# A change to a kernel

A Trainium2 kernel in raw Bass. Each change is traced through the code before it is run; then its result is given, and at the end why.

## The inputs

From the reference program:

~~~python
kernel_name = 'mk_audio_tower_d1_tok_audfeat4096_r4_b67b80'
~~~

The reference program's inputs, by name, type and shape:

~~~text
x: float32 [32, 256, 256]
L0_tok_W_proj: float32 [1024, 1024]
L0_tok_b_proj: float32 [1024]
L0_tok_ln_g: float32 [1024]
L0_tok_ln_b: float32 [1024]
L0_tok_W_wgen: float32 [1024, 40]
L0_tok_b_wgen: float32 [40]
L0_tok_W_ff: float32 [1024, 1024]
L0_tok_b_ff: float32 [1024]
L0_attn_w_qkv: float32 [1536, 1024]
L0_attn_b_qkv: float32 [1536]
L0_attn_w_o: float32 [1024, 512]
L0_attn_b_o: float32 [1024]
L0_ffn_up: float32 [16, 64, 256]
L0_ffn_down: float32 [16, 256, 64]
L0_ffn_perm: int32 [1024]
~~~

## The kernel

This version passes the check below. Parts that the changes do not touch are left out, as marked.

~~~python
import concourse.bass as bass
from concourse import mybir
from contextlib import ExitStack
BATCH, FRAMES, CHANNELS, STRIDE = 32, 256, 256, 4
SEQ = FRAMES // STRIDE
D = CHANNELS * STRIDE
TOKENS = BATCH * SEQ
P = 128
KB = D // P
N = 512
CH = TOKENS // N
TILES = N // P
TAPS, CONV_HEADS = 5, 8
LOGITS = TAPS * CONV_HEADS
# ... lines 15 to 17 left out
FF_HEADS, FF_IN, FF_MID = 16, 64, 256
FFB = 2 * FF_MID // P
# ... lines 20 to 25 left out
UNITS = TILES * CONV_HEADS
def audio_tower(nc, x_t, w_proj, w_ff, w_gen, w_qkv_t, w_o_t, up, down, vecs, perm, *outs):
# ... lines 28 to 34 left out
    band_s = nc.dram_tensor("band_s", [UNITS * BAND], F32, kind="Internal").ap()
    ctx = ExitStack()
    with ctx:
        base = (nc.sbuf_base + 63) // 64 * 64
        def place(name, shape, dt, at):
            return nc.alloc_sbuf_tensor_at(name, shape, dt, offset=base + at)
        def sem(name):
            return ctx.enter_context(nc.semaphore(name))
        KIB = 1024
        R1, R2, CONST = 0, 64 * KIB, 128 * KIB
        STAGE = CONST + 7 * KIB
        LNT = STAGE + 8 * KIB
        E = LNT + 10 * KIB
# ... lines 48 to 71 left out
        wp_h = place("wp_h", [P, KB, D], F32R, R1)
        wp_l = place("wp_l", [P, KB, D], F32R, R1 + 32 * KIB)
        xa_h = place("xa_h", [P, KB, N], F32R, E)
        xa_l = place("xa_l", [P, KB, N], F32R, E + 16 * KIB)
        xs = place("xs", [P, KB, N], F32, R2)
        ho = place("ho", [P, KB, N], F32, R2 + 16 * KIB)
        zero = place("zero", [P, UNITS * BAND // P], F32, E + 32 * KIB)
        mean_t = place("mean_t", [P, N], F32, E + 52 * KIB)
        db0 = place("db0", [P, KB, N], F32, R2 + 32 * KIB)
        band0 = place("band0", [P, UNITS, P], F32, R2 + 32 * KIB)
        yb0 = place("yb0", [P, KB, N], F32, R2 + 48 * KIB)
        wf_h = place("wf_h", [P, KB, D], F32R, R2)
        wf_l = place("wf_l", [P, KB, D], F32R, R2 + 32 * KIB)
        db = place("db", [P, KB, N], F32, R1)
        yb = place("yb", [P, KB, N], F32, R1 + 16 * KIB)
        cv_h = place("cv_h", [P, KB, N], F32R, R1 + 32 * KIB)
        cv_l = place("cv_l", [P, KB, N], F32R, R1 + 48 * KIB)
# ... lines 89 to 99 left out
        fo = [place(f"fo{i}", [P, N], F32, at)
              for i, at in enumerate((E + 50 * KIB, E + 52 * KIB, LNT + 2 * KIB, LNT + 4 * KIB))]
        sq0 = place("sq0", [P, 2, N], F32, E + 32 * KIB)
        d3 = place("d3", [P, KB, N], F32, R1 + 16 * KIB)
        dc = place("dc", [P, KB, N], F32, R1)
        v_h = place("v_h", [P, TILES, PART], F32R, R1 + 16 * KIB)
        v_l = place("v_l", [P, TILES, PART], F32R, R1 + 24 * KIB)
        wk_h = place("wk_h", [P, KB, PART], F32R, R1 + 32 * KIB)
        wk_l = place("wk_l", [P, KB, PART], F32R, R1 + 48 * KIB)
        wv_h = place("wv_h", [P, KB, PART], F32R, R2)
        wv_l = place("wv_l", [P, KB, PART], F32R, R2 + 16 * KIB)
        wq_h = place("wq_h", [P, KB, PART], F32R, R2 + 32 * KIB)
        wq_l = place("wq_l", [P, KB, PART], F32R, R2 + 48 * KIB)
# ... lines 113 to 118 left out
        pt_l = place("pt_l", [P, 2, N], F32R, E + 48 * KIB)
        vo = place("vo", [P, N], F32, E + 52 * KIB)
        wo_h = place("wo_h", [P, PAIRS, D], F32R, R2)
        wo_l = place("wo_l", [P, PAIRS, D], F32R, R2 + 16 * KIB)
        vs_h = place("vs_h", [P, PAIRS, N], F32R, R1)
        vs_l = place("vs_l", [P, PAIRS, N], F32R, R1 + 8 * KIB)
# ... lines 125 to 139 stand in the diff
        rtd = place("rtd", [P, N], F32, E + 50 * KIB)
        bank = [ctx.enter_context(nc.psum_tensor(f"bank{i}", [P, N], F32)) for i in range(8)]
        LN_BANK = 6
        const_ld = sem("const_ld")
        masks_ok = sem("masks_ok")
        stage_ld = [sem(f"stage_ld{i}") for i in range(4)]
        w_hi = sem("w_hi")
        w_lo_v = sem("w_lo_v")
        w_lo_g = sem("w_lo_g")
        wg_ok = sem("wg_ok")
        zero_ok, band_zeroed = sem("zero_ok"), sem("band_zeroed")
        a_ld = [sem(f"a_ld{k}") for k in range(KB)]
        a_hi, a_lo, a_used, a_mm, a_ev = (sem(s) for s in ("a_hi", "a_lo", "a_used", "a_mm", "a_ev"))
        a_st = [sem(f"a_st{g}") for g in range(2)]
        ln_pool, ln_mean, ln_d, ln_sq, ln_var, ln_std, ln_rstd = (
            sem(s) for s in ("ln_pool", "ln_mean", "ln_d", "ln_sq", "ln_var", "ln_std", "ln_rstd"))
        st_copied, mean_st, rstd_st = sem("st_copied"), sem("mean_st"), sem("rstd_st")
        b_ld, y_cent = sem("b_ld"), sem("y_cent")
        y_scaled, y_b, yr_hi, yr_lo, yr_used, lg_ev, lgt_mm = (
            sem(s) for s in ("y_scaled", "y_b", "yr_hi", "yr_lo", "yr_used", "lg_ev", "lgt_mm"))
        sm5, exp5, skewed = (sem(s) for s in ("sm5", "exp5", "skewed"))
        band_ld = [sem(f"band_ld{i}") for i in range(2)]
        yt_mm, at_mm, yt_hi, ar_hi, yt_lo, ar_lo = (
            sem(s) for s in ("yt_mm", "at_mm", "yt_hi", "ar_hi", "yt_lo", "ar_lo"))
        cv_mm, cv_hi, cv_lo, ff_mm, ff_ev, ff_add = (
            sem(s) for s in ("cv_mm", "cv_hi", "cv_lo", "ff_mm", "ff_ev", "ff_add"))
        res_ld = [sem(f"res_ld{i}") for i in range(2)]
        fo_st = [sem(f"fo_st{i}") for i in range(4)]
        c_ld, xc_sc, xc_hi, xc_lo, xc_used = (sem(s) for s in ("c_ld", "xc_sc", "xc_hi", "xc_lo", "xc_used"))
        v_mm, v_hi, v_lo, qk_mm, qk_hi, qk_lo = (
            sem(s) for s in ("v_mm", "v_hi", "v_lo", "qk_mm", "qk_hi", "qk_lo"))
        s_mm, s_masked, s_max, s_sub, s_exp, s_sum, s_rec, s_norm = (
            sem(s) for s in ("s_mm", "s_masked", "s_max", "s_sub", "s_exp", "s_sum", "s_rec", "s_norm"))
        pt_mm, pt_hi, pt_lo, pv_mm, vo_ev, vo_st = (
            sem(s) for s in ("pt_mm", "pt_hi", "pt_lo", "pv_mm", "vo_ev", "vo_st"))
        vs_ld, vs_hi, vs_lo, vs_used, o_mm, o_ev = (
            sem(s) for s in ("vs_ld", "vs_hi", "vs_lo", "vs_used", "o_mm", "o_ev"))
        o_ld = [[sem(f"o_ld{i}{g}") for g in range(2)] for i in range(2)]
# ... lines 178 to 185 stand in the diff
                    e.wait_ge(s, c * per + k)
            else:
                e.wait_ge(s, c * per + k)
        def chunks(e, first, last, body):
            body(first)
# ... lines 191 to 198 left out
        def weight_units():
            units = []
            for half in range(2):
                for k in range(KB):
                    cols = slice(half * N, half * N + N)
                    units.append((w_proj[k * P:(k + 1) * P, cols], wp_h[:, k, cols], wp_l[:, k, cols], "v"))
            for half in range(2):
                for k in range(KB):
                    cols = slice(half * N, half * N + N)
                    units.append((w_ff[k * P:(k + 1) * P, cols], wf_h[:, k, cols], wf_l[:, k, cols], "g"))
            for k in range(KB):
                units.append((w_qkv_t[k * P:(k + 1) * P, 2 * PART:3 * PART], wv_h[:, k, :], wv_l[:, k, :], "v"))
            for k in range(KB):
                for col, h, l, who in ((0, wq_h, wq_l, "g" if k < 4 else "v"), (1, wk_h, wk_l, "v")):
                    units.append((w_qkv_t[k * P:(k + 1) * P, col * PART:(col + 1) * PART],
                                  h[:, k, :], l[:, k, :], who))
            for half in range(2):
                for k in range(PAIRS):
                    cols = slice(half * N, half * N + N)
                    units.append((w_o_t[k * P:(k + 1) * P, cols], wo_h[:, k, cols], wo_l[:, k, cols], "g"))
            for head in range(0, FF_HEADS, 4):
                src = down[head:head + 4].rearrange("h (b p) d -> p h b d", p=P)
                sl = slice(2 * head, 2 * head + 8)
# ... lines 222 to 228 stand in the diff
        lo_before = [[sum(1 for u in units[:n] if u[3] == who) for n in range(len(units) + 1)] for who in "vg"]
        def wait_units(e, upto):
            if lo_before[0][upto]:
                e.wait_ge(w_lo_v, lo_before[0][upto])
            if lo_before[1][upto]:
                e.wait_ge(w_lo_g, lo_before[1][upto])
        def unit_load(e, u):
            if u >= 4:
                who = 0 if units[u - 4][3] == "v" else 1
                e.wait_ge((w_lo_v, w_lo_g)[who], lo_before[who][u - 3])
            src = units[u][0]
            if U_DN <= u < U_UP:
                for i in range(4):
                    e.dma_start(stage[:, u % 4, i * P:(i + 1) * P].rearrange("p (b d) -> p b d", b=2),
                                src[:, i]).then_inc(stage_ld[u % 4], 16)
            else:
                dst = stage[:, u % 4, :]
                if u >= U_UP:
                    for i in range(2):
                        for s in range(2):
                            e.dma_start(stage[64 * s:64 * s + 64, u % 4, i * FF_MID:(i + 1) * FF_MID],
                                        up[4 * (u - U_UP) + 2 * i + s]).then_inc(stage_ld[u % 4], 16)
                else:
                    e.dma_start(dst, src).then_inc(stage_ld[u % 4], 16)
        def slot_count(u):
            return sum(16 * (4 if v >= U_DN else 1) for v in range(u % 4, u + 1, 4))
        def unit_views(u):
            st = stage[:, u % 4, :]
# ... lines 257 to 263 stand in the diff
                h, l = (t.rearrange("p (a s b) (c d) -> p a s b c d", a=2, s=2, c=2)[:, :, s, :, s, :]
                        for t in (units[u][1], units[u][2]))
                out_views.append((v4[:, :, s], h, l))
            return out_views
        def unit_hi(act, u):
            act.wait_ge(stage_ld[u % 4], slot_count(u))
            for i, (st, h, _) in enumerate(unit_views(u)):
                ins = act.activation(h, st, ACT.Copy)
            ins.then_inc(w_hi, 1)
        def unit_lo(e, u):
            e.wait_ge(w_hi, u + 1)
            e.wait_ge(stage_ld[u % 4], slot_count(u))
            s = w_lo_v if units[u][3] == "v" else w_lo_g
            for i, (st, h, l) in enumerate(unit_views(u)):
                ins = e.tensor_tensor(l, st, h.bitcast(F32), ALU.subtract)
            ins.then_inc(s, 1)
        def split3(pe, o, w_hl, x_hl, start, stop):
            (wh, wl), (xh, xl) = w_hl, x_hl
            pe.matmul(o, wh, xh, start=start, stop=False)
            pe.matmul(o, wh, xl, start=False, stop=False)
            return pe.matmul(o, wl, xh, start=False, stop=stop)
# ... lines 285 to 293 left out
        def ln_center_dve(v, L, k, src, dst):
            if k == 0:
                since(v, ln_mean, L, 1, 1)
            v.tensor_tensor(dst, src, bank[LN_BANK][:, :], ALU.subtract).then_inc(ln_d, 1)
# ... lines 298 to 302 left out
        def squares(L):
            return sq0 if isinstance(L, int) and L == CH else sq
# ... lines 305 to 330 left out
        def stat_copy_act(act, L, S):
# ... lines 332 to 334 left out
            act.activation(mean_t[:, :], bank[LN_BANK][:, :], ACT.Copy).then_inc(st_copied, 1)
        def stat_center(e, L, S, k, src):
# ... lines 337 to 340 left out
            e.tensor_tensor(sq[:, k % 2, :], src, mean_t[:, :], ALU.subtract).then_inc(ln_d, 1)
# ... lines 342 to 347 left out
        def stat_var_pe(pe, L, S, b=LN_BANK):
            since(pe, ln_pool, L, 14, 14)
            since(pe, st_copied, S, 1, 1)
            for t in range(TILES):
                tokens = vacc[:, :].rearrange("q (p t) -> q t p", t=TILES)[:, t, :]
                mm = pe.matmul(bank[b][:, t:t + 1], tokens, mean_w[:, 0:1],
                               start=True, stop=True)
            mm.then_inc(ln_var, 1)
# ... lines 356 to 365 left out
        def _(sp):
# ... lines 367 to 393 left out
            def b_load(n):
# ... lines 395 to 404 left out
                dst = db0 if n == 0 else db
                sp.dma_start(dst[:, :, :], h0_s[n]).then_inc(b_ld, 16)
                sp.dma_start(mt[:, :], stat_s[n, 0].partition_broadcast(P)).then_inc(b_ld, 16)
                sp.dma_start(rt[:, :], stat_s[n, 1].partition_broadcast(P)).then_inc(b_ld, 16)
            def band_skew(n):
# ... lines 410 to 414 left out
                dst = band_s.rearrange("(u n) -> u n", u=UNITS)[:, 0:P * (P + 1)]
                dst = dst.rearrange("u (t n) -> t u n", t=P)[:, :, 0:TAPS]
                sp.dma_start(dst, wk5[:, :, :]).then_inc(skewed, 16)
            def band_load(n):
# ... lines 419 to 423 left out
                src = band_s.rearrange("(u n) -> u n", u=UNITS)[:, TAPS - 1:TAPS - 1 + P * P]
                src = src.rearrange("u (p n) -> p u n", p=P)
                dst = band0 if n == 0 else band
                for i in range(2):
                    part = slice(i * UNITS // 2, (i + 1) * UNITS // 2)
                    sp.dma_start(dst[:, part, :], src[:, part, :]).then_inc(band_ld[i], 16)
# ... lines 430 to 496 left out
            def h2_load(c):
                if c == 0:
                    sp.wait_ge(qk_mm, 8 * CH)
                elif c == 1:
                    sp.wait_ge(pv_mm, 8 * CH)
# ... lines 502 to 531 left out
            def d_stat_load(n):
                sp.wait_ge(mean_st, 16 * (CH + n + 1))
                sp.wait_ge(rstd_st, 16 * (CH + n + 1))
                if n > 0:
                    sp.wait_ge(xd_sc, 8 * n)
                sp.dma_start(mtd[:, :], stat_s[CH + n, 0].partition_broadcast(P)).then_inc(d_ld, 16)
                sp.dma_start(rtd[:, :], stat_s[CH + n, 1].partition_broadcast(P)).then_inc(d_ld, 16)
# ... lines 539 to 558 left out
            sp.wait_ge(d_st, 16 * KB * CH)
        @block.gpsimd
        def _(g):
# ... lines 562 to 566 left out
            for s in range(P // SEQ):
                part = slice(s * SEQ, (s + 1) * SEQ)
# ... lines 569 to 600 left out
            for u in range(U_FF, U_V):
                unit_lo(g, u)
# ... lines 603 to 620 left out
            for u in range(U_V, U_O):
                if units[u][3] == "g":
                    unit_lo(g, u)
            with g.Fori(1, CH) as n:
# ... lines 625 to 627 left out
                for k in range(KB):
                    g.tensor_tensor(dc[:, k, :], dc[:, k, :], rstd[:, :], ALU.mult).then_inc(xc_sc, 1)
            g.wait_ge(v_mm, 4 * CH)
            for u in range(U_O, U_DN):
                unit_lo(g, u)
            g.wait_ge(qk_mm, 8 * CH)
            g.memset(dn_h[:, :, :].bitcast(F32), 0.0).then_inc(dn_zero, 1)
            g.memset(dn_l[:, :, :].bitcast(F32), 0.0).then_inc(dn_zero, 1)
# ... lines 636 to 641 stand in the diff
                    stat_sum_pool(g, 2 * CH + c, k, lambda i: h2[c % 2][:, i, :])
            def gather(n, ks=range(KB)):
                for half in range(2):
                    g.wait_ge(o_st[n % 2][half], 16 * (n // 2 + 1))
                if n == 1:
                    g.wait_ge(o_mm, 8 * CH)
                    g.wait_ge(g_ld, 16 * KB)
                if n >= 2:
                    g.wait_ge(d_st, 16 * KB * (n - 1))
                for k in ks:
                    g.indirect_dma_start(out=hg[:, hg_block(n) + k, :], out_offset=None, in_=h2_s[n],
                                         in_offset=bass.IndirectOffsetOnAxis(ap=rows[:, k:k + 1], axis=0))\
                     .then_inc(g_ld, 16)
            def scatter(c, k):
                g.wait_ge(d_ev, 8 * c + k + 1)
                g.indirect_dma_start(out=outs[c],
                                     out_offset=bass.IndirectOffsetOnAxis(ap=rows[:, k:k + 1], axis=0),
                                     in_=hg[:, hg_block(c) + k, :], in_offset=None).then_inc(d_st, 16)
            g.wait_ge(const_ld, 32)
            o_sum(0)
            for c in range(1, CH):
                if c == 2:
                    gather(0, range(4))
                if c == 3:
                    g.wait_ge(g_ld, 64)
                    gather(0, range(4, KB))
# ... lines 668 to 678 stand in the diff
                    gather(c + 1)
                for a in range(KB + 1):
                    if c == 0:
                        for k in STAT_AT.get(a, ()):
                            if k > 0:
# ... lines 684 to 689 left out
            g.wait_ge(d_st, 16 * KB * CH)
        @block.scalar
        def _(act):
            act.dma_start(wg_raw[:, :, :], w_gen.rearrange("(k p) n -> p k n", p=P)).then_inc(wg_ok, 16)
            def a_high(c, k):
                since(act, a_ld[k], c, 16, 16)
                released(act, c - 1, k, KB, a_used, a_mm)
                act.activation(xa_h[:, k, :], xs[:, k, :], ACT.Copy).then_inc(a_hi, 1)
# ... lines 698 to 703 left out
            act.activation(wg[:, :, 0, :], wg_raw[:, :, :], ACT.Copy).then_inc(wg_ok, 1)
# ... lines 705 to 711 left out
            def a_step(c):
                if not (isinstance(c, int) and c == 0):
# ... lines 714 to 717 left out
                if not (isinstance(c, int) and c == 0):
# ... lines 719 to 729 left out
            def y_base(n, k):
# ... lines 731 to 733 left out
                src, dst = (db0, yb0) if isinstance(n, int) and n == 0 else (db, yb)
                act.activation(dst[:, k, :], src[:, k, :], ACT.Identity,
                               bias=vec[:, LN_B + k:LN_B + k + 1]).then_inc(y_b, 1)
            def y_high(n, k):
                since(act, yr_used, n, 8, k - 1)
                src = db0 if isinstance(n, int) and n == 0 else db
                act.activation(yr_h[:, k % 2, :], src[:, k, :], ACT.Identity,
# ... lines 741 to 749 left out
            def turn_evac(n, h):
                since(act, yt_mm, n, 8, h + 1)
                since(act, cv_mm, n, 8, h - 1)
                act.activation(yt_h[:, h % 2, :], bank[YT_BANK + h % 2][:, :], ACT.Copy).then_inc(yt_hi, 1)
                since(act, at_mm, n, 8, h + 1)
                act.activation(ar_h[:, h % 2, :], bank[AT_BANK + h % 2][:, :], ACT.Copy).then_inc(ar_hi, 1)
            def conv_high(n, h):
                since(act, cv_mm, n, 8, h + 1)
                act.activation(cv_h[:, h, :], bank[CV_BANK + h % 2][:, :], ACT.Copy).then_inc(cv_hi, 1)
# ... lines 759 to 807 left out
            def xc_high(n, k):
                since(act, xc_sc, n, 8, k + 1)
                released(act, n - 1, k, KB, xc_used, qk_mm)
                act.activation(xc_h[:, k, :], dc[:, k, :], ACT.Copy).then_inc(xc_hi, 1)
# ... lines 812 to 858 left out
            def c_pt(c, m, banks=PT_BANK):
                for j in range(2):
                    since(act, pt_mm, c, 8, 2 * m + j + 1)
                    since(act, pv_mm, c, 8, 2 * m + j - 1)
                    act.activation(pt_h[:, j, :], bank[banks[j]][:, :], ACT.Copy).then_inc(pt_hi, 1)
            def c_vals(c, m):
                for j in range(2):
                    rowsj = slice(HEAD * j, HEAD * j + HEAD)
                    since(act, pv_mm, c, 8, 2 * m + j + 1)
# ... lines 868 to 873 left out
            def c_values(c, ts):
                for t in ts:
                    since(act, v_mm, c, 4, t + 1)
                    since(act, pv_mm, c - 1, 8, 8)
                    act.activation(v_h[:, t, :], bank[t][:, :], ACT.Copy).then_inc(v_hi, 1)
            def vs_high(c, ks):
                for k in ks:
                    since(act, vs_ld, c, 16, 16)
                    released(act, c - 1, k, PAIRS, vs_used, o_mm)
                    src = vs0 if c == 0 else vs
                    act.activation(vs_h[:, k, :], src[:, k, :], ACT.Copy).then_inc(vs_hi, 1)
# ... lines 885 to 888 left out
            def c_step(c, ahead):
                later = not (isinstance(c, int) and c == 0)
# ... lines 891 to 924 left out
                if not ahead:
                    act.wait_ge(dn_zero, 2)
                    for u in range(U_DN, U_UP):
                        unit_hi(act, u)
                c_pt(c, 3, PT_BANK if ahead else PT_LAST[1])
                if not ahead:
                    c_vals(c, 3)
            chunks(act, 0, CH - 1, lambda c: c_step(c, True))
            c_step(CH - 1, False)
# ... lines 934 to 940 stand in the diff
                    if c == 1:
                        act.wait_ge(vo_st, 64 * CH)
                    stat_copy_act(act, L, CH + c - 1)
                    for k in range(KB):
                        stat_square_act(act, L, k)
# ... lines 946 to 956 left out
                if c == 1:
                    for u in range(U_UP, U_END):
                        unit_hi(act, u)
            def gelus(c, a):
                for i in range(FFB):
                    since(act, up_mm, c, 32, 4 * a + i + 1)
                    since(act, g_lo, c, 32, 4 * a + i - 3)
                    act.activation(gt[:, i, :], bank[i][:, :], ACT.Gelu).then_inc(gelu_ok, 1)
                    since(act, gelu_ok, c, 32, 4 * a + i + 1)
                    since(act, g_used, c, 32, 4 * a + i - 3)
                    act.activation(g_h[:, i, :], gt[:, i, :], ACT.Copy).then_inc(g_hi, 1)
            def d_step(c, ahead):
                first = isinstance(c, int) and c == 0
# ... lines 970 to 985 left out
        def _(v):
            def a_low(c, k):
                since(v, a_hi, c, 8, k + 1)
                v.tensor_tensor(xa_l[:, k, :], xs[:, k, :], xa_h[:, k, :].bitcast(F32),
                                ALU.subtract).then_inc(a_lo, 1)
            for k in range(KB):
                unit_lo(v, U_PROJ + k)
                a_low(0, k)
            for k in range(KB):
                unit_lo(v, U_PROJ + KB + k)
            v.wait_ge(wg_ok, 17)
            v.tensor_tensor(wg[:, :, 1, :], wg_raw[:, :, :], wg[:, :, 0, :].bitcast(F32), ALU.subtract).then_inc(wg_ok, 1)
# ... lines 998 to 1007 left out
            def y_center(n, k):
                if k == 0:
                    since(v, b_ld, n, 48, 48)
                t = db0 if isinstance(n, int) and n == 0 else db
                v.tensor_tensor(t[:, k, :], t[:, k, :], mt[:, :], ALU.subtract).then_inc(y_cent, 1)
            def y_scale(n, k):
                since(v, y_cent, n, 8, k + 1)
                t = db0 if isinstance(n, int) and n == 0 else db
                v.scalar_tensor_tensor(out=t[:, k, :], in0=t[:, k, :], scalar=vec[:, LN_G + k:LN_G + k + 1],
                                       in1=rt[:, :], op0=ALU.mult, op1=ALU.mult).then_inc(y_scaled, 1)
# ... lines 1018 to 1022 left out
            def y_low(n, k):
                since(v, y_b, n, 8, k + 1)
                since(v, yr_hi, n, 8, k + 1)
                src = yb0 if isinstance(n, int) and n == 0 else yb
                v.tensor_tensor(yr_l[:, k % 2, :], src[:, k, :], yr_h[:, k % 2, :].bitcast(F32),
                                ALU.subtract).then_inc(yr_lo, 1)
            def gates(n):
# ... lines 1030 to 1038 left out
                v.tensor_tensor(lg5[:, :, :], lg5[:, :, :], mx5[:, :].unsqueeze(2).to_broadcast(per),
                                ALU.subtract).then_inc(sm5, 1)
# ... lines 1041 to 1044 left out
                v.tensor_tensor(wk5[:, :, :], lg5[:, :, :], valid[:, :].unsqueeze(1).to_broadcast(per),
                                ALU.mult).then_inc(sm5, 1)
                since(v, sm5, n, 7, 6)
                v.tensor_tensor(wk5[:, :, :], wk5[:, :, :], su5[:, :].unsqueeze(2).to_broadcast(per),
                                ALU.mult).then_inc(sm5, 1)
            def turn_low(n, h):
                since(v, yt_hi, n, 8, h + 1)
                v.tensor_tensor(yt_l[:, h % 2, :], bank[YT_BANK + h % 2][:, :],
                                yt_h[:, h % 2, :].bitcast(F32), ALU.subtract).then_inc(yt_lo, 1)
                since(v, ar_hi, n, 8, h + 1)
                v.tensor_tensor(ar_l[:, h % 2, :], bank[AT_BANK + h % 2][:, :],
                                ar_h[:, h % 2, :].bitcast(F32), ALU.subtract).then_inc(ar_lo, 1)
            def conv_low(n, h):
                since(v, cv_hi, n, 8, h + 1)
                v.tensor_tensor(cv_l[:, h, :], bank[CV_BANK + h % 2][:, :],
                                cv_h[:, h, :].bitcast(F32), ALU.subtract).then_inc(cv_lo, 1)
# ... lines 1061 to 1075 left out
            def center_last(k):
                v.tensor_tensor(d3[:, k, :], ho[:, k, :], mean_t[:, :], ALU.subtract).then_inc(ln_d, 1)
# ... lines 1078 to 1104 left out
            def c_scale_first():
                ln_rstd_dve(v, CH)
                v.wait_ge(ln_sq, 8 * CH + 8)
                for k in range(KB):
                    v.tensor_tensor(dc[:, k, :], dc[:, k, :], rstd[:, :], ALU.mult).then_inc(xc_sc, 1)
            def xc_low(n, k):
                since(v, xc_hi, n, 8, k + 1)
                since(v, xc_sc, n, 8, k + 1)
                v.tensor_tensor(xc_l[:, k, :], dc[:, k, :], xc_h[:, k, :].bitcast(F32),
                                ALU.subtract).then_inc(xc_lo, 1)
            def c_qk(c, m):
                for i, b0 in ((0, B_Q), (1, B_K)):
                    since(v, qk_hi, c, 8, 2 * m + i + 1)
                    v.scalar_tensor_tensor(out=qk_l[:, i, :], in0=bank[i][:, :],
                                           scalar=vec[:, b0 + m:b0 + m + 1], in1=qk_h[:, i, :].bitcast(F32),
                                           op0=ALU.add, op1=ALU.subtract).then_inc(qk_lo, 1)
            def c_softmax_in(c, m):
                for j in range(2):
# ... lines 1123 to 1127 left out
                    v.copy_predicated(view, masked[:, :].unsqueeze(1).to_broadcast([P, TILES, P]),
                                      negs[:, :].unsqueeze(1).to_broadcast([P, TILES, P])).then_inc(s_masked, 1)
# ... lines 1130 to 1133 left out
                    v.tensor_tensor(pr[:, j, :].rearrange("p (t n) -> p t n", t=TILES), view,
                                    smax[:, j, :].unsqueeze(2).to_broadcast([P, TILES, P]),
                                    ALU.subtract).then_inc(s_sub, 1)
            def c_softmax_out(c, m):
                for j in range(2):
# ... lines 1139 to 1145 left out
                    v.tensor_tensor(view, view, ssum[:, j, :].unsqueeze(2).to_broadcast([P, TILES, P]),
                                    ALU.mult).then_inc(s_norm, 1)
            def c_pt(c, m, banks=PT_BANK):
                for j in range(2):
                    since(v, pt_hi, c, 8, 2 * m + j + 1)
                    v.tensor_tensor(pt_l[:, j, :], bank[banks[j]][:, :], pt_h[:, j, :].bitcast(F32),
                                    ALU.subtract).then_inc(pt_lo, 1)
# ... lines 1153 to 1156 left out
            for u in range(U_V, U_V + 16):
                if units[u][3] == "v":
                    unit_lo(v, u)
            def c_values(c, ts):
                for t in ts:
                    since(v, v_hi, c, 4, t + 1)
                    v.tensor_tensor(v_l[:, t, :], bank[t][:, :], v_h[:, t, :].bitcast(F32),
                                    ALU.subtract).then_inc(v_lo, 1)
            c_values(0, range(TILES))
            for u in range(U_V + 16, U_O):
                if units[u][3] == "v":
                    unit_lo(v, u)
            c_qk(0, 0)
            def o_low(c, ks):
                for k in ks:
                    since(v, vs_hi, c, 4, k + 1)
                    src = vs0 if c == 0 else vs
                    v.tensor_tensor(vs_l[:, k, :], src[:, k, :], vs_h[:, k, :].bitcast(F32),
                                    ALU.subtract).then_inc(vs_lo, 1)
            def c_step(c, ahead):
                later = not (isinstance(c, int) and c == 0)
# ... lines 1178 to 1208 left out
            def o_evac(c, ms):
                for m in ms:
                    v.wait_ge(o_ld[c % 2][m // 4], 16 * (c // 2 + 1))
                    v.wait_ge(o_mm, 8 * c + m + 1)
# ... lines 1213 to 1223 left out
            def d_prep(n, ks):
                for k in ks:
                    if k == 0 and isinstance(n, int) and n == 0:
                        v.wait_ge(g_ld, 64)
                        v.wait_ge(d_ld, 32)
                    elif k == 0:
                        since(v, g_ld, n, 16 * KB, 16 * KB)
# ... lines 1231 to 1251 stand in the diff
                o_evac(c, A_GROUPS[0])
                for k in range(4, KB) if c > 0 else ():
                    o_center(c - 1, [k])
                    if c == CH - 1:
                        d_prep(0, [k - 4])
# ... lines 1257 to 1267 left out
                    stat_recip_dve(v, 2 * CH + c - 1)
            def d_add(c, a):
                since(v, g_used, c, 32, 4 * a + 4)
                if isinstance(c, int):
                    dst, src = hg[:, hg_block(c) + a, :], bank[4 + a % 2][:, :]
# ... lines 1273 to 1278 stand in the diff
                    for i in range(FFB):
                        since(v, g_hi, c, 32, 4 * a + i + 1)
                        v.tensor_tensor(g_l[:, i, :], gt[:, i, :], g_h[:, i, :].bitcast(F32),
                                        ALU.subtract).then_inc(g_lo, 1)
                    if a >= 1:
# ... lines 1284 to 1289 left out
                            xd_low(0, k)
                        d_prep(0, [k + 2 for k in XD_FIRST.get(a, ()) if k + 2 < KB])
                        if a == 0:
                            stat_recip_dve(v, 3 * CH - 2)
                    if ahead:
                        d_prep(c + 1, XD_PREP.get(a, ()))
# ... lines 1296 to 1302 stand in the diff
            chunks(v, 0, CH - 1, lambda c: d_step(c, True))
            d_step(CH - 1, False)
            d_add(CH - 1, KB - 1)
        @block.tensor
        def _(pe):
            def a_group(c, g, k):
                ms = A_GROUPS[g]
                if k == 0:
                    since(pe, a_ev, c - 1, 8, ms[-1] + 1)
                    if g == 2 and isinstance(c, int) and c == CH - 1:
# ... lines 1313 to 1317 left out
                if isinstance(c, int) and c == 0 and g < 2:
                    wait_units(pe, U_PROJ + KB * g + k + 1)
                for m in ms:
                    cols = slice(m * P, (m + 1) * P)
                    mm = split3(pe, bank[m][:, :], (wp_h[:, k, cols], wp_l[:, k, cols]),
                                (xa_h[:, k, :], xa_l[:, k, :]), k == 0, k == KB - 1)
                    if k == KB - 1:
                        mm.then_inc(a_mm, 1)
                if g == 2 and k < KB - 1:
                    mm.then_inc(a_used, 1)
            def a_step(c):
                later = not (isinstance(c, int) and c == 0)
                for g in range(3):
                    for k in range(KB):
                        a_group(c, g, k)
                        if later and (g, k) == (0, 2):
                            if isinstance(c, int):
# ... lines 1335 to 1343 left out
            def gate_block(n, k):
                since(pe, yr_lo, n, 8, k + 1)
                if k == 0:
                    if isinstance(n, int) and n < 2:
# ... lines 1348 to 1350 left out
                for whole in (True, False) if k == 0 else (False, True):
                    if whole:
                        mm = pe.matmul(bank[7][0:2 * LOGITS, :], wg[:, k, :, :], yr_h[:, k % 2, :],
                                       start=k == 0, stop=k == KB - 1)
                    else:
                        mm = pe.matmul(bank[7][0:LOGITS, :], wg[:, k, 0, :], yr_l[:, k % 2, :],
                                       start=False, stop=False)
                mm.then_inc(yr_used, 1)
            def gate_turn(n):
                for t in range(TILES):
                    mm = pe.matmul(bank[gate_turn_bank(n)][:, t * LOGITS:(t + 1) * LOGITS],
                                   lg[:, t * P:(t + 1) * P], fold[0:2 * LOGITS, :], start=True, stop=True)
                mm.then_inc(lgt_mm, 1)
            def turn(n, h):
                first = isinstance(n, int) and n == 0
# ... lines 1366 to 1376 left out
                for t in range(TILES):
                    mm = pe.transpose(bank[YT_BANK + h % 2][:, t * P:(t + 1) * P], y[:, h, t * P:(t + 1) * P],
                                      ident[:, :])
                mm.then_inc(yt_mm, 1)
# ... lines 1381 to 1384 left out
                for t in range(TILES):
                    mm = pe.transpose(bank[AT_BANK + h % 2][:, t * P:(t + 1) * P], b[:, h * TILES + t, :],
                                      ident[:, :])
                mm.then_inc(at_mm, 1)
            def conv(n, h):
# ... lines 1390 to 1395 left out
                for t in range(TILES):
                    cols = slice(t * P, (t + 1) * P)
                    mm = split3(pe, bank[CV_BANK + h % 2][:, cols], (yt_h[:, h % 2, cols], yt_l[:, h % 2, cols]),
                                (ar_h[:, h % 2, cols], ar_l[:, h % 2, cols]), True, True)
                mm.then_inc(cv_mm, 1)
            def ff_group(c, g, k):
# ... lines 1402 to 1406 left out
                for m in ms:
                    cols = slice(m * P, (m + 1) * P)
                    mm = split3(pe, bank[m][:, :], (wf_h[:, k, cols], wf_l[:, k, cols]),
                                (cv_h[:, k, :], cv_l[:, k, :]), k == 0, k == KB - 1)
                    if k == KB - 1:
                        mm.then_inc(ff_mm, 1)
# ... lines 1413 to 1473 left out
            def c_values(c, ts, beside=None):
# ... lines 1475 to 1480 left out
                for k in range(KB):
# ... lines 1482 to 1486 left out
                    for t in ts:
                        cols = slice(t * P, (t + 1) * P)
                        mm = split3(pe, bank[t][:, :], (xc_h[:, k, cols], xc_l[:, k, cols]),
                                    (wv_h[:, k, :], wv_l[:, k, :]), k == 0, k == KB - 1)
                        if k == KB - 1:
                            mm.then_inc(v_mm, 1)
            def c_qk(c, m, beside=None):
# ... lines 1494 to 1498 left out
                cols = slice(m * P, (m + 1) * P)
                for k in range(KB):
# ... lines 1501 to 1504 left out
                    for i, (wh, wl) in enumerate(((wq_h, wq_l), (wk_h, wk_l))):
                        mm = split3(pe, bank[i][:, :], (wh[:, k, cols], wl[:, k, cols]),
                                    (xc_h[:, k, :], xc_l[:, k, :]), k == 0, k == KB - 1)
                        if k == KB - 1:
                            mm.then_inc(qk_mm, 1)
                    if m == PAIRS - 1 and k < KB - 1:
                        mm.then_inc(xc_used, 1)
                    if beside and k == 3:
                        beside()
            def c_scores(c, m):
                since(pe, qk_lo, c, 8, 2 * m + 2)
                for j in range(2):
                    since(pe, s_sub, c, 8, 2 * m + j - 1)
                    r = slice(HEAD * j, HEAD * j + HEAD)
                    for t in range(TILES):
                        cols = slice(t * P, (t + 1) * P)
                        mm = split3(pe, bank[4 + j][:, cols], (qk_h[r, 0, cols], qk_l[r, 0, cols]),
                                    (qk_h[r, 1, cols], qk_l[r, 1, cols]), True, True)
                    mm.then_inc(s_mm, 1)
            def c_turn(c, m, banks=PT_BANK):
                for j in range(2):
# ... lines 1526 to 1529 left out
                    for t in range(TILES):
                        cols = slice(t * P, (t + 1) * P)
                        mm = pe.transpose(bank[banks[j]][:, cols], pr[:, j, cols], ident[:, :])
                    mm.then_inc(pt_mm, 1)
            def c_mix(c, m, js=(0, 1)):
                for j in js:
# ... lines 1536 to 1538 left out
                    for t in range(TILES):
                        cols = slice(t * P, (t + 1) * P)
                        pair = slice(m * P, (m + 1) * P)
                        mm = split3(pe, bank[7][:, cols], (v_h[:, t, pair], v_l[:, t, pair]),
                                    (pt_h[:, j, cols], pt_l[:, j, cols]), True, True)
                    mm.then_inc(pv_mm, 1)
            def c_step(c, ahead):
                later = not (isinstance(c, int) and c == 0)
# ... lines 1547 to 1575 left out
            def o_group(c, g, k):
# ... lines 1577 to 1587 left out
                for m in ms:
                    cols = slice(m * P, (m + 1) * P)
                    mm = split3(pe, bank[m][:, :], (wo_h[:, k, cols], wo_l[:, k, cols]),
                                (vs_h[:, k, :], vs_l[:, k, :]), k == 0, k == PAIRS - 1)
                    if k == PAIRS - 1:
                        mm.then_inc(o_mm, 1)
                if g == 2 and k < PAIRS - 1:
                    mm.then_inc(vs_used, 1)
# ... lines 1596 to 1616 left out
                            stat_mean_pe(pe, 2 * CH + c - 1)
                        if c > 0 and (g, k) == (2, 3):
                            pe.wait_ge(o_ev, 8 * c + VAR_BANK + 1)
                            stat_var_pe(pe, 2 * CH + c - 1, CH + c - 1, VAR_BANK)
            def ff_up(c, a, i):
                j, blk = i // 2, i % 2
# ... lines 1623 to 1632 stand in the diff
                if i == 0:
                    since(pe, d_ev, c, 8, a - 1)
                mm = split3(pe, bank[4 + a % 2][:, :], (dn_h[:, FFB * a + i, :], dn_l[:, FFB * a + i, :]),
                            (g_h[:, i, :], g_l[:, i, :]), i == 0, i == FFB - 1)
                mm.then_inc(g_used, 1)
            def d_step(c, ahead):
                for a in range(KB):
                    for i in range(FFB):
                        if a + 1 < KB:
                            ff_up(c, a + 1, i)
                        elif ahead:
                            ff_up(c + 1, 0, i)
                        ff_down(c, a, i)
                    if isinstance(c, int) and c == 0 and a == 1:
                        stat_mean_pe(pe, 3 * CH - 1)
# ... lines 1648 to 1654 stand in the diff
                ff_up(0, 0, i)
            pe.wait_ge(o_ev, 8 * CH)
            chunks(pe, 0, CH - 1, lambda c: d_step(c, True))
            d_step(CH - 1, False)
A_GROUPS = [(0, 1, 2), (3, 4, 5), (6, 7)]
YT_BANK, AT_BANK, CV_BANK = 0, 2, 4
GATES_AT = [{0: (0,), 1: (1, 2), 2: (3, 4), 3: (5, 6), 4: (7,)}, {4: (0, 1), 5: (2, 3), 6: (4, 5), 7: (6, 7)}]
TURN_AFTER = [6, 8]
PT_BANK, PT_LAST = (2, 3), ((6, 3), (6, 7))
SUM_SPLIT = 5
VAR_BANK = 3
XD_PREP = {3: (0, 1), 4: (2, 3), 5: (4, 5), 6: (6, 7)}
# ... lines 1667 to 1672 stand in the diff
    return 0 if isinstance(n, int) and n == 0 else 7
def kernel(**inputs):
    import numpy as np
    import concourse.bacc as bacc
    from concourse.bass_utils import run_bass_kernel_spmd
    a = {k: np.asarray(v) for k, v in inputs.items()}
    def cols(v):
        return v.reshape(-1, P).T
    arrays = {
# ... lines 1682 to 1689 left out
        "vecs": np.concatenate([cols(a["L0_tok_b_proj"]), cols(a["L0_tok_ln_g"]), cols(a["L0_tok_ln_b"]),
                                cols(a["L0_tok_b_ff"]), cols(a["L0_attn_b_o"]), cols(a["L0_attn_b_qkv"]),
                                cols(np.pad(a["L0_tok_b_wgen"], (0, P - LOGITS)))], axis=1),
        "perm": cols(a["L0_ffn_perm"]),
# ... lines 1694 to 1696 left out
    for name, v in arrays.items():
        v = np.ascontiguousarray(v)
        given[name] = v
        args.append(nc.dram_tensor(name, v.shape, mybir.dt.from_np(v.dtype), kind="ExternalInput").ap())
    for c in range(CH):
        args.append(nc.dram_tensor(f"out_{c}", (D, N), mybir.dt.float32, kind="ExternalOutput").ap())
# ... lines 1703 to 1706 left out
~~~

## The check

Each version is built for the chip and then run in the instruction-level simulator with its race detector on. The run must end, and the outputs must be finite and agree with the reference within bounds. A version can fail by a data race, a semaphore race, a deadlock, NaN or inf, wrong values, a read of memory that it has not written, or a refusal by the build. The simulator fills memory that was never written with NaN and refuses most reads of bytes that still belong to an earlier tile.

## Change 1, to the kernel above

~~~diff
--- before.py
+++ after.py
@@ -125,15 +125,16 @@
         vs = place("vs", [P, PAIRS, N], F32, E + 16 * KIB)
         vs0 = place("vs0", [P, PAIRS, N], F32, LNT)
         h2 = [place(f"h2_{i}", [P, KB, N], F32, E + 32 * i * KIB) for i in range(2)]
-        up_h = place("up_h", [P, KB, FF_MID], F32R, R1 + 16 * KIB)
-        up_l = place("up_l", [P, KB, FF_MID], F32R, R1 + 24 * KIB)
+        up_h = place("up_h", [P, KB, 2, FF_MID], F32R, R1 + 16 * KIB)
+        up_l = [place(f"up_l{i}", [P, KB // 2, 2, FF_MID], F32R, at)
+                for i, at in enumerate((R2 + 48 * KIB, R1 + 8 * KIB))]
         dn_h = place("dn_h", [P, KB * FFB, P], F32R, R1 + 32 * KIB)
         dn_l = place("dn_l", [P, KB * FFB, P], F32R, R1 + 48 * KIB)
         gt = place("gt", [P, FFB, N], F32, R2)
         g_h = place("g_h", [P, FFB, N], F32R, R2 + 8 * KIB)
         g_l = place("g_l", [P, FFB, N], F32R, R1)
         hg = place("hg", [P, 2 * KB, N], F32, R2 + 16 * KIB)
-        dd = place("dd", [P, KB, N], F32, R2 + 48 * KIB)
+        dd = place("dd", [P, DD_SLOTS, N], F32, R2 + 56 * KIB)
         xd_h = place("xd_h", [P, KB, N], F32R, E)
         xd_l = place("xd_l", [P, KB, N], F32R, E + 16 * KIB)
         mtd = place("mtd", [P, N], F32, E + 48 * KIB)
@@ -178,8 +179,12 @@
         o_st = [[sem(f"o_st{i}{g}") for g in range(2)] for i in range(2)]
         d_ld, d_cent = sem("d_ld"), sem("d_cent")
         g_ld, xd_sc, xd_hi, xd_lo = (sem(s) for s in ("g_ld", "xd_sc", "xd_hi", "xd_lo"))
-        up_mm, gelu_ok, g_hi, g_lo, g_used, d_ev, d_st, dn_zero = (
-            sem(s) for s in ("up_mm", "gelu_ok", "g_hi", "g_lo", "g_used", "d_ev", "d_st", "dn_zero"))
+        up_mm, gelu_ok, g_hi, g_lo, g_used, d_ev, d_st, dn_zero, up_zero, up_first = (
+            sem(s) for s in ("up_mm", "gelu_ok", "g_hi", "g_lo", "g_used", "d_ev", "d_st", "dn_zero", "up_zero", "up_first"))
+        def up_pad(e, t):
+            for j in range(2):
+                other = slice(FF_IN * (1 - j), FF_IN * (2 - j))
+                e.memset(t[other, :, j, :].bitcast(F32), 0.0).then_inc(up_zero, 1)
         def since(e, s, c, per, k):
             if isinstance(c, int):
                 if c * per + k > 0:
@@ -222,7 +227,7 @@
                 units.append((src, dn_h[:, sl, :], dn_l[:, sl, :], "g"))
             for k in range(0, KB, 2):
                 src = up[2 * k:2 * k + 4].rearrange("(a s) d m -> (s d) a m", s=2)
-                units.append((src, up_h[:, k:k + 2, :], up_l[:, k:k + 2, :], "g"))
+                units.append((src, up_h[:, k:k + 2, :, :], up_l[k // 4][:, k % 4:k % 4 + 2, :, :], "g"))
             return units
         units = weight_units()
         U_PROJ, U_FF, U_V, U_QK, U_O, U_DN, U_UP, U_END = 0, 16, 32, 40, 56, 64, 68, 72
@@ -257,7 +262,9 @@
             if u < U_DN:
                 return [(st, units[u][1], units[u][2])]
             if u >= U_UP:
-                return [(st.rearrange("p (a m) -> p a m", a=2), units[u][1], units[u][2])]
+                v3 = st.rearrange("p (a m) -> p a m", a=2)
+                halves = [slice(FF_IN * j, FF_IN * (j + 1)) for j in range(2)]
+                return [(v3[r], units[u][1][r, :, j, :], units[u][2][r, :, j, :]) for j, r in enumerate(halves)]
             v4 = st.rearrange("p (a s b d) -> p a s b d", a=2, s=2, b=2)
             out_views = []
             for s in range(2):
@@ -636,6 +643,17 @@
             g.wait_ge(dn_zero, 2)
             for u in range(U_DN, U_UP):
                 unit_lo(g, u)
+            def up_lo(us):
+                g.drain()
+                for u in us:
+                    g.wait_ge(w_hi, u + 1)
+                    g.wait_ge(stage_ld[u % 4], slot_count(u))
+                    for j, (st, h, l) in enumerate(unit_views(u)):
+                        if j:
+                            g.wait_ge(up_first, u - U_UP + 1)
+                        ins = g.tensor_tensor(l, st, h.bitcast(F32), ALU.subtract)
+                        ins.then_inc((up_first, w_lo_g)[j], 1)
+                    g.wait_ge(w_lo_g, lo_before[1][u + 1])
             def o_sum(c):
                 for k in range(1, SUM_SPLIT):
                     g.wait_ge(o_ev, 8 * c + k + 1)
@@ -668,11 +686,12 @@
                 ln_var_pool(g, 2 * CH + c - 1)
                 o_sum(c)
                 if c == 1:
-                    for u in range(U_UP, U_END):
-                        unit_lo(g, u)
+                    up_lo(range(U_UP, U_UP + 2))
+            g.wait_ge(o_mm, 8 * CH)
+            up_lo(range(U_UP + 2, U_END))
             def d_scale(n, k):
                 g.wait_ge(d_cent, 8 * n + k + 1)
-                g.tensor_tensor(dd[:, k, :], dd[:, k, :], rtd[:, :], ALU.mult).then_inc(xd_sc, 1)
+                g.tensor_tensor(dd[:, k % DD_SLOTS, :], dd[:, k % DD_SLOTS, :], rtd[:, :], ALU.mult).then_inc(xd_sc, 1)
             gather(1)
             for c in range(CH):
                 if c > 0 and c + 1 < CH:
@@ -934,7 +953,7 @@
             def xd_high(n, k):
                 since(act, xd_sc, n, 8, k + 1)
                 since(act, up_mm, n - 1, 32, 4 * k + 4)
-                act.activation(xd_h[:, k, :], dd[:, k, :], ACT.Copy).then_inc(xd_hi, 1)
+                act.activation(xd_h[:, k, :], dd[:, k % DD_SLOTS, :], ACT.Copy).then_inc(xd_hi, 1)
             for c in range(CH):
                 if c > 0:
                     L = 2 * CH + c - 1
@@ -1231,21 +1250,26 @@
                         since(v, d_ld, n, 32, 32)
                     elif k == 4 and isinstance(n, int) and n == 0:
                         v.wait_ge(g_ld, 128)
-                    since(v, xd_lo, n - 1, 8, k + 1)
-                    since(v, xd_hi, n - 1, 8, k + 1)
+                    since(v, xd_lo, n, 8, k + 1 - DD_SLOTS)
+                    since(v, xd_hi, n, 8, k + 1 - DD_SLOTS)
+                    slot = k % DD_SLOTS
                     if isinstance(n, int):
-                        dst, src, mean = dd[:, k, :], hg[:, hg_block(n) + k, :], mtd[:, :]
+                        dst, src, mean = dd[:, slot, :], hg[:, hg_block(n) + k, :], mtd[:, :]
                     else:
-                        dst, src, mean = dd[:, k:k + 1, :], hg[:, bass.ds(hg_block(n) + k, 1), :], mtd[:, :].unsqueeze(1)
+                        dst, src, mean = dd[:, slot:slot + 1, :], hg[:, bass.ds(hg_block(n) + k, 1), :], mtd[:, :].unsqueeze(1)
                     v.tensor_tensor(dst, src, mean, ALU.subtract).then_inc(d_cent, 1)
                 for k in ks if isinstance(n, int) and n == 0 else ():
                     v.wait_ge(d_cent, k + 1)
-                    v.tensor_tensor(dd[:, k, :], dd[:, k, :], rtd[:, :], ALU.mult).then_inc(xd_sc, 1)
+                    v.tensor_tensor(dd[:, k % DD_SLOTS, :], dd[:, k % DD_SLOTS, :], rtd[:, :],
+                                    ALU.mult).then_inc(xd_sc, 1)
             def xd_low(n, k):
                 since(v, xd_sc, n, 8, k + 1)
                 since(v, xd_hi, n, 8, k + 1)
-                v.tensor_tensor(xd_l[:, k, :], dd[:, k, :], xd_h[:, k, :].bitcast(F32),
+                v.tensor_tensor(xd_l[:, k, :], dd[:, k % DD_SLOTS, :], xd_h[:, k, :].bitcast(F32),
                                 ALU.subtract).then_inc(xd_lo, 1)
+            up_pad(v, up_l[0])
+            v.wait_ge(pv_mm, 8 * CH)
+            up_pad(v, up_h)
             for c in range(CH):
                 if c > 0:
                     o_center(c - 1, range(4))
@@ -1273,6 +1297,7 @@
                 else:
                     dst, src = hg[:, bass.ds(hg_block(c) + a, 1), :], bank[4 + a % 2][:, :].unsqueeze(1)
                 v.tensor_tensor(dst, src, dst, ALU.add).then_inc(d_ev, 1)
+            up_pad(v, up_l[1])
             def d_step(c, ahead):
                 first = isinstance(c, int) and c == 0
                 for a in range(KB):
@@ -1296,7 +1321,7 @@
                         for k in XD_SPLIT.get(a, ()):
                             since(v, xd_sc, c + 1, 8, k + 1)
                             since(v, up_mm, c, 32, 4 * k + 4)
-                            v.tensor_copy(xd_h[:, k, :], dd[:, k, :]).then_inc(xd_hi, 1)
+                            v.tensor_copy(xd_h[:, k, :], dd[:, k % DD_SLOTS, :]).then_inc(xd_hi, 1)
                             xd_low(c + 1, k)
                 if first:
                     stat_recip_dve(v, 3 * CH - 1)
@@ -1623,10 +1648,12 @@
                 if i == 0:
                     since(pe, xd_lo, c, 8, a + 1)
                 since(pe, gelu_ok, c, 32, 4 * a + i - 3)
-                r = slice(FF_IN * j, FF_IN * (j + 1))
                 cols = slice(blk * P, (blk + 1) * P)
-                mm = split3(pe, bank[i][:, :], (up_h[r, a, cols], up_l[r, a, cols]),
-                            (xd_h[r, a, :], xd_l[r, a, :]), True, True)
+                if isinstance(c, int) and (c, a, i) == (0, 4, 0):
+                    wait_units(pe, U_END)
+                    pe.wait_ge(up_zero, 6)
+                mm = split3(pe, bank[i][:, :], (up_h[:, a, j, cols], up_l[a // 4][:, a % 4, j, cols]),
+                            (xd_h[:, a, :], xd_l[:, a, :]), True, True)
                 mm.then_inc(up_mm, 1)
             def ff_down(c, a, i):
                 since(pe, g_lo, c, 32, 4 * a + i + 1)
@@ -1648,7 +1675,8 @@
                 if isinstance(c, int) and c == 0:
                     stat_var_pe(pe, 3 * CH - 1, 2 * CH - 1)
             pe.wait_ge(o_ev, 8 * (CH - 1) + 4)
-            wait_units(pe, U_END)
+            wait_units(pe, U_UP + 2)
+            pe.wait_ge(up_zero, 4)
             for i in range(FFB):
                 if i == VAR_BANK:
                     pe.wait_ge(ln_std, 3 * CH - 1)
@@ -1667,6 +1695,7 @@
 XD_FIRST = {0: (2, 3), 1: (4, 5), 2: (6, 7)}
 STAT_AT = {2: (0, 1), 4: (2, 3), 5: (4,), 6: (5,), 7: (6, 7)}
 XD_SPLIT = {4: (0, 1), 5: (2, 3), 6: (4, 5), 7: (6, 7)}
+DD_SLOTS = 4
 def hg_block(n):
     return (n + 1) % 2 * KB
 def gate_turn_bank(n):
~~~

### Trace

1. Hunks in order.
- Placement: `up_h` grows to [P,8,2,256] at R1+16K; `up_l` becomes two halves at R2+48K and R1+8K; `dd` shrinks to 4 slots at R2+56K.
- New semaphores `up_zero`, `up_first`; new `up_pad`, two memsets per call, each +1 on `up_zero`.
- `weight_units` and `unit_views`: up units write diagonal blocks `[r, :, j, :]`.
- GpSimd: new `up_lo`; units 68, 69 at c == 1, units 70, 71 after `o_mm >= 32`.
- `dd` index becomes `k % DD_SLOTS` in `d_scale`, `xd_high`, `d_prep`, `xd_low` and the `tensor_copy`; the `d_prep` waits change.
- VectorE: `up_pad` of `up_l[0]`, of `up_h` after `pv_mm`, of `up_l[1]` after the o loop.
- PE: `ff_up` contracts over 128 partitions; waits `up_zero >= 4` and, at (0,4,0), `>= 6`.

2. Bytes. CH = 2048/512 = 4, KB = 8, FFB = 4. `up_h` is 8·2·256·4 = 16 KiB, R1+16..32K, ending where `dn_h` starts. Each `up_l` half is 8 KiB: R2+48..56K and R1+8..16K. `dd` is 4·512·4 = 8 KiB, R2+56..64K, ending at CONST. `g_l` holds R1..+8K and `hg` R2+16..48K. No phase-D tensor overlaps another, and nothing leaves R1 or R2.

3. Values and legality. `up_pad` with j = 0 gives `other = slice(64, 128)`, j = 1 gives `slice(0, 64)`. `unit_views` writes partitions 0..63 of block j = 0 and 64..127 of block j = 1, the exact complement, so pads and data never share bytes. `unit_load` puts head `4*(u-68) + 2*i + s` at partitions 64s, column block i, which matches `v3[r]` with a = i. The matmul sums the head's 64 rows plus 64 rows of zeros times finite `xd`. In each `tensor_tensor`, `st`, `h` and `l` start at the same partition. The memset through `.bitcast(F32)` on an F32R tensor is a 4-byte SBUF write, legal for VectorE.

4. Can a pad overwrite live data?
- `up_l[0]` lies on `wq_l` (R2+48K), read by the qk matmuls. `up_pad(v, up_l[0])` has no wait of its own. Earlier on VectorE, `c_qk` waits `qk_hi` up to `2*m+i+1` = 8 for c = 3. The producer of `qk_hi` is left out; by its name it evacuates banks finished under `qk_mm`. The printed lines show no conflict.
- `up_h` lies on `v_h`, `v_l`, read by `c_mix`. `v.wait_ge(pv_mm, 8 * CH)` waits for all 32 increments and closes it.
- `up_l[1]` lies on `vs_l` (R1+8K), read by `o_group`. The pad follows the o loop, where `o_evac` waits `o_mm >= 8*c+m+1`. That reaches 32 for c = 3, m = 7 if the last group is evacuated in the left-out lines 1257..1267, which `pe.wait_ge(o_ev, 8 * CH)` demands. `vs_l`'s own writer `o_low` is covered through those matmuls.

5. Data writes into `up_l`. Units 68, 69 have k = 0, 2 and go to `up_l[0]`; GpSimd has passed `g.wait_ge(qk_mm, 8 * CH)` before them. Units 70, 71 go to `up_l[1]` behind `g.wait_ge(o_mm, 8 * CH)`, so `vs_l` is dead. ScalarE's `unit_hi` at c == 1 follows `act.wait_ge(vo_st, 64 * CH)`, which stands behind the `pv_mm` waits of `c_vals`, so the larger `up_h` range over `v_l` is free.

6. `up_lo` counts. Unit 68 waits `w_hi >= 69`, issues j = 0 with +1 on `up_first`, waits `up_first >= 1`, issues j = 1 with +1 on `w_lo_g`, and waits for it. Unit 71 waits `up_first >= 4`. Each unit still adds exactly 1 to `w_lo_g`, after both halves, so `lo_before` stays right.

7. Does delaying units 70, 71 block a load? `unit_load(u)` waits on the low part of u−4, so loads 68..71 need only units 64..67, and no load follows 71. `unit_hi` needs only `stage_ld`. PE's o matmuls need nothing from GpSimd's code after `o_mm >= 32`: `ln_var_pool` for c−1 = 2 and `o_sum(3)` come before it. The stat sum and `gather(1)` come later than the two units, only a delay. No cycle forms.

8. `up_zero` waits. All six increments come from VectorE in the order `up_l[0]` (1, 2), `up_h` (3, 4), `up_l[1]` (5, 6). The Trainium skill's page "PSUM — Partial Sum Buffer" gives the VectorE queue as strict FIFO, so 4 names the first two pads and 6 all three. `ff_up` for a = 0..3 reads `up_h[:, a]` and `up_l[0]`, units 68, 69, covered by `wait_units(pe, U_UP + 2)` and `up_zero >= 4`. `ff_up(0, 4, 0)` is issued in `d_step(0)` at a = 3; `chunks` runs `body(first)` with an integer, so the guard fires and waits `U_END` and 6. VectorE issues the third pad right after the o loop, whose waits need only PE work before the d steps.

9. `dd` slots in chunk 0. In the o loop at c = 3, `d_prep(0, [k - 4])` fills k = 0..3 into slots 0..3; the waits are k+1−4 ≤ 0 and `since` skips them. In `d_step(0)`, a = 0 has `XD_FIRST` (2, 3): `xd_low(0, 2)`, `xd_low(0, 3)`, then `d_prep(0, [4, 5])`, waiting `xd_lo`, `xd_hi` ≥ 1, 2 for slots 0, 1. At a = 1: `xd_low` 4, 5, then prep 6, 7 waiting ≥ 3, 4. At a = 2: `xd_low` 6, 7. `xd_low(0, 0)` and `(0, 1)` sit in left-out lines; `xd_low(0, 0)` precedes `ff_up(0, 0, 0)`, which waits `xd_lo >= 1`. Every wait names work already issued or owed by ScalarE, whose `xd_high` needs only `xd_sc`.

10. Steady state, n = c+1. `XD_PREP`: a = 3 preps 0, 1, waiting 8n−3, 8n−2, the previous chunk's k = 4, 5 in the same slots. a = 4 preps 2, 3, waiting 8n−1, 8n, then splits 0, 1. a = 5 preps 4, 5, waiting 8n+1, 8n+2, met by the split at a = 4. a = 6 preps 6, 7, waiting 8n+3, 8n+4, met by the split at a = 5. For n = 1 the values run 5..12, for n = 3 they run 21..28; all are positive, so the register form inside the loop is safe. `d_scale` on GpSimd waits `d_cent` and precedes the split through `xd_sc`, so its access to a slot ends before `xd_lo` rises.

11. First write of `dd` at R2+56K overwrites the upper half of `wq_l`, as the old 16 KiB `dd` range included; it comes after `o_evac` waits on `o_mm`, later than every qk matmul in PE program order.

12. Weighing. Values, counts and slot reuse agree, and no wait cycle was found. The riskiest new access is `up_pad(v, up_l[0])` over `wq_l`, which carries no wait itself and rests on `since(v, qk_hi, c, 8, 2 * m + i + 1)` in `c_qk`; next comes the pad over `vs_l`, closed by `v.wait_ge(o_mm, 8 * c + m + 1)`. The version should pass.

Verdict before the run: it passes the check (chance of passing: 71 in 100).

### Result

The version passed the check. It also gave the right result on a Trainium2 chip.

## Why change 1 passed

A near version failed with a data race:

~~~text
RaceCondition: Serialization hazard (Pool instruction with Q7 core 4 writing SBUF partitions 64-79 then Pool instruction with Q7 core 0 writing SBUF partitions 64-79): the earlier instruction is Pool instruction #229 and engine Pool is only synchronized with Pool instructions through #221 when the current instruction issues; two Q7 cores both reading, or both writing, the same 16 SBUF partitions at the same time can corrupt data and hang the Pool engine (seen on trn2 hardware). Make the Pool engine wait for the earlier instruction's completion before it issues the current one.
Earlier instruction:
[cut]
~~~

From that version to this one:

~~~diff
--- before.py
+++ after.py
@@ -180,6 +180,6 @@
         d_ld, d_cent = sem("d_ld"), sem("d_cent")
         g_ld, xd_sc, xd_hi, xd_lo = (sem(s) for s in ("g_ld", "xd_sc", "xd_hi", "xd_lo"))
-        up_mm, gelu_ok, g_hi, g_lo, g_used, d_ev, d_st, dn_zero, up_zero = (
-            sem(s) for s in ("up_mm", "gelu_ok", "g_hi", "g_lo", "g_used", "d_ev", "d_st", "dn_zero", "up_zero"))
+        up_mm, gelu_ok, g_hi, g_lo, g_used, d_ev, d_st, dn_zero, up_zero, up_first = (
+            sem(s) for s in ("up_mm", "gelu_ok", "g_hi", "g_lo", "g_used", "d_ev", "d_st", "dn_zero", "up_zero", "up_first"))
         def up_pad(e, t):
             for j in range(2):
@@ -644,7 +644,15 @@
             for u in range(U_DN, U_UP):
                 unit_lo(g, u)
-            up_pad(g, up_l[0])
-            g.wait_ge(pv_mm, 8 * CH)
-            up_pad(g, up_h)
+            def up_lo(us):
+                g.drain()
+                for u in us:
+                    g.wait_ge(w_hi, u + 1)
+                    g.wait_ge(stage_ld[u % 4], slot_count(u))
+                    for j, (st, h, l) in enumerate(unit_views(u)):
+                        if j:
+                            g.wait_ge(up_first, u - U_UP + 1)
+                        ins = g.tensor_tensor(l, st, h.bitcast(F32), ALU.subtract)
+                        ins.then_inc((up_first, w_lo_g)[j], 1)
+                    g.wait_ge(w_lo_g, lo_before[1][u + 1])
             def o_sum(c):
                 for k in range(1, SUM_SPLIT):
@@ -679,10 +687,7 @@
                 o_sum(c)
                 if c == 1:
-                    for u in range(U_UP, U_UP + 2):
-                        unit_lo(g, u)
+                    up_lo(range(U_UP, U_UP + 2))
             g.wait_ge(o_mm, 8 * CH)
-            up_pad(g, up_l[1])
-            for u in range(U_UP + 2, U_END):
-                unit_lo(g, u)
+            up_lo(range(U_UP + 2, U_END))
             def d_scale(n, k):
                 g.wait_ge(d_cent, 8 * n + k + 1)
@@ -1263,4 +1268,7 @@
                 v.tensor_tensor(xd_l[:, k, :], dd[:, k % DD_SLOTS, :], xd_h[:, k, :].bitcast(F32),
                                 ALU.subtract).then_inc(xd_lo, 1)
+            up_pad(v, up_l[0])
+            v.wait_ge(pv_mm, 8 * CH)
+            up_pad(v, up_h)
             for c in range(CH):
                 if c > 0:
@@ -1290,4 +1298,5 @@
                     dst, src = hg[:, bass.ds(hg_block(c) + a, 1), :], bank[4 + a % 2][:, :].unsqueeze(1)
                 v.tensor_tensor(dst, src, dst, ALU.add).then_inc(d_ev, 1)
+            up_pad(v, up_l[1])
             def d_step(c, ahead):
                 first = isinstance(c, int) and c == 0
~~~

The place most likely to break was GpSimd's work on 64-partition halves. The new `unit_views` splits each up unit into partitions 0..63 and 64..127, and `up_pad` writes the same two ranges. In a Pool compute instruction the Q7 cores are counted from the operand's start partition: on partitions 64..79 an instruction starting at 0 uses core 4, one starting at 64 uses core 0. The message names exactly that pair, both writing, and calls it a hazard seen on trn2. The Trainium skill's "GPSIMD Engine Reference" adds that consecutive Pool instructions are no barrier between cores.

In the near version `up_pad(g, up_l[0])` followed `unit_lo(g, u)` over `range(U_DN, U_UP)` with no wait. The message cuts the instruction names; likely #229 is one of those 128-partition subtracts and the later one is the first memset, on `slice(64, 128)`.

The passing version moves all three pads to VectorE. The start-64 subtract stays on GpSimd inside `up_lo`, fenced: `g.drain()` retires earlier Pool work, `g.wait_ge(up_first, u - U_UP + 1)` holds the start-64 half until the start-0 half completes, and `g.wait_ge(w_lo_g, lo_before[1][u + 1])` holds the next Pool instruction until it is done. In the original kernel the up units covered all 128 partitions, so each core kept its own range.

The trace in hindsight. The pass was reached without the real risk: no step tests Q7 cores from different start partitions, and `g.drain()` is never mentioned. Step 6 counts `up_first` and `w_lo_g` correctly but not what they fence; step 12 ranks the pad over `wq_l` first instead.

A recount of the byte ranges and semaphore counts agrees with steps 2 and 6.

Steps 4 (`qk_hi`, last `o_evac`), 7 (loads) and 9 (`xd_low` 0, 1) rested on left-out lines. The run settles these doubts: no race, deadlock or wrong value.

To carry over. When a change gives GpSimd compute instructions that start at a partition other than 0, check that each is separated by a drain or a completion wait from the Pool instructions before and after it that touch the same partitions from another start.
